# A change to a kernel

A Trainium2 kernel in raw Bass. Each change is traced through the code before it is run; then its result is given, and at the end why.

## The inputs

From the reference program:

~~~python
kernel_name = 'mk_conv_preact_d4_conv_nchw128_r4_88e4a0'
~~~

The reference program's inputs, by name, type and shape:

~~~text
x: float32 [16, 32, 32, 32]
L0_conv_router_w: float32 [128, 8]
L0_conv_w1: float32 [8, 128, 512]
L0_conv_w2: float32 [8, 256, 128]
L1_conv_w_om: float32 [27, 32, 3, 3]
L1_conv_b_om: float32 [27]
L1_conv_w: float32 [32, 32, 3, 3]
L1_conv_b: float32 [32]
L1_conv_gamma: float32 [32]
L1_conv_beta: float32 [32]
L1_conv_bn_mean: float32 [32]
L1_conv_bn_var: float32 [32]
L2_conv_W_enc: float32 [32, 256]
L2_conv_b_enc: float32 [256]
L2_conv_log_dt: float32 [256]
L2_conv_A_log_real: float32 [256, 4]
L2_conv_A_imag: float32 [256, 4]
L2_conv_C_real: float32 [256, 4]
L2_conv_C_imag: float32 [256, 4]
L2_conv_D: float32 [256]
L2_conv_W_glu: float32 [256, 512]
L2_conv_b_glu: float32 [512]
L2_conv_ln_gamma: float32 [256]
L2_conv_ln_beta: float32 [256]
L2_conv_W_dec: float32 [256, 32]
L2_conv_b_dec: float32 [32]
L3_conv_dw_w: float32 [32, 1, 7, 7]
L3_conv_dw_b: float32 [32]
L3_conv_ln_g: float32 [32]
L3_conv_ln_b: float32 [32]
L3_conv_w1: float32 [128, 32]
L3_conv_b1: float32 [128]
L3_conv_w2: float32 [32, 128]
L3_conv_b2: float32 [32]
L3_conv_ls: float32 [32]
~~~

## The kernel

This version passes the check below. Parts that the changes do not touch are left out, as marked.

~~~python
from contextlib import ExitStack
import numpy as np
import concourse.bass as bass
from concourse import mybir
B, C, H, W = 16, 32, 32, 32
P = 128
GI = P // C
NS = B // GI
HW = H * W
HALF = 512
EPS = 1e-5
PT = 2
NE = 8
HID = 256
TOK = (H // PT) * (W // PT)
D0 = C * PT * PT
# ... lines 17 to 25 left out
NT = HW // P
# ... lines 27 to 32 left out
JJ = 4
# ... lines 34 to 37 left out
GROUPS = (((0, 1), (2, 3)),) * 3 + (((0, 1), (2,), (3,)),)
# ... lines 39 to 42 left out
def sums(s):
    bunches = {0: ((0,), (1,), (2, 3)), NS - 1: GROUPS[NS - 1]}.get(s, ((0, 1), (2, 3)))
    return [(images, n) for images in bunches for n in range(2)]
def summed(s, m):
    return sum(len(sums(i)) for i in range(s)) + m
def tiles(s):
    return [(g, n * NJ + j, m) for m, (images, n) in enumerate(sums(s)) for j in range(NJ) for g in images]
TILES = [tiles(s) for s in range(NS)]
def last_tile(s, m):
    return max(t for t, tile in enumerate(TILES[s]) if tile[2] == m)
def place_in(s, m, g):
    images = sums(s)[m][0]
    return images.index(g) if len(images) > 1 else m % 2
def used(a, u):
    return sum(len(units(i)) // PAIR * (PAIR - 1) for i in range(a)) + u // PAIR * (PAIR - 1) + u % PAIR + 1
def pieces(a):
    return ((0, 2), (2, NJ), (NJ, NT)) if a == 0 else ((0, NJ), (NJ, NT))
# ... lines 60 to 64 left out
FOLDED = NS - 1
PARTS = FOLDED + len(GROUPS[NS - 1])
FINAL = (NS - 1, len(GROUPS[NS - 1]) - 1)
# ... lines 68 to 71 left out
def width(s):
    return HALF if s < FOLDED else frows(s) * W
def folded_in(s):
    return sum(folds(i) for i in range(FOLDED, s + 1))
def group_of(s):
    return min(s, FOLDED)
def halves(s):
    return range(2) if s < FOLDED else range(1)
def images_of(s):
    return ALL if s < FOLDED else GROUPS[FOLDED][s - FOLDED]
def nth(s, n):
    return 2 * min(s, FOLDED) + max(s - FOLDED, 0) + n
PE_TAPS = (3, 3, 11, 0, 16, 24)
READY = max(PE_TAPS[FOLDED:])
# ... lines 86 to 94 left out
    at, out = 0, {}
# ... lines 96 to 106 left out
CONSTS, NCONST = columns([
    ("ident", P), ("image_row", GI * KK), ("mean32", P), ("mean256", C),
# ... lines 109 to 118 left out
class Banks:
# ... lines 120 to 122 left out
        for name, bank in plan:
# ... lines 124 to 133 left out
    def read(self, eng, *name):
        b, k = self.where[name]
        eng.wait_ge(self.free[b], FROM + k + 1)
# ... lines 137 to 143 left out
    def wait(self, n=None):
# ... lines 145 to 183 left out
        self.at = {}
    def next(self, banks):
        k = self.at.get(banks, 0)
        self.at[banks] = k + 1
        return banks[k % len(banks)]
def bank_plan():
    plan, turns = [], Turns()
    for step in range(-1, NS + 1):
        alone = step <= 0
        third = (5, 6, 7) if step < NS - 1 else (5, 6, 7, 0, 1, 2)
        def use(banks, *names):
            plan.extend((name, turns.next(banks)) for name in names)
        for kind, *k in order(step):
# ... lines 197 to 200 left out
            elif kind == "l0_gates":
                use(small, ("turned", k[0]))
            elif kind == "l0_unit":
# ... lines 204 to 208 left out
            elif kind == "s4d":
                use(head, *(("turned_k", i) for i in range(3)))
            elif kind == "decoder":
                use(head, ("colmean",), ("constant",))
            elif kind == "l1_conv":
                use(head, *(("omc", k[0], n) for n in k[1]))
            elif kind == "l1_om":
                use(head, *(("om", k[0], n) for n in k[1]))
            elif kind == "l1_table":
                use(head, ("table", *k))
            elif kind == "turn":
                use((3,), ("sampled", *k))
            elif kind == "dcn":
                use((3,), ("dcn", *k))
            elif kind == "l2_y":
                use(third, ("y", *k))
            elif kind == "l2_g":
                use(third, ("gb", *k), ("ga", *k))
            elif kind == "l2_z":
                use(third, ("z", *k))
            elif kind == "l2_close":
                use(third, *((x, *k) for x in ("mu", "sq", "dec")))
            elif kind == "l3_head" and PE_TAPS[k[0]]:
                use(third if k[0] <= FOLDED else (4,) if k[0] < PARTS - 1 else (3,), *(("tap", k[0], n) for n in halves(k[0])))
            elif kind == "l3_sum":
                use(third, *(("mu3", k[0], n) for n in halves(k[0])))
            elif kind == "l3_center":
                use(third, *(("sq3", k[0], n) for n in halves(k[0])))
            elif kind == "l3_mlp":
# ... lines 238 to 242 left out
def head_a(a):
    parts = [("l1_norm", a)]
    if a == 0:
        parts += [("l1_rows", a)]
        for n in range(len(pieces(a))):
            parts += [(kind, a, (n,)) for kind in ("l1_conv", "l1_om", "l1_index", "l1_share")]
        return parts
    if a < SPLIT:
        parts += [("l1_conv", a, (0,)), ("l1_table", a, 0), ("l1_table", a, 1), ("l1_om", a, (0,)), ("l1_index", a, (0,))]
        parts += [("l1_table", a, t) for t in range(2, TPARTS)]
        parts += [("l1_share", a, (0,)), ("l1_conv", a, (1,)), ("l1_om", a, (1,)), ("l1_index", a, (1,))]
        return parts + [("l1_share", a, (1,))]
    parts += [("l1_conv", a, (0, 1)), ("l1_table", a, 0), ("l1_om", a, (0, 1)), ("l1_table", a, 1)]
    parts += [("l1_index", a, (0, 1)), ("l1_table", a, 2), ("l1_share", a, (0, 1))]
    return parts + [("l1_table", a, t) for t in range(3, TPARTS)]
def order_b(s):
    parts = []
    for t in range(NT * GI + 1):
        if t:
            parts.append((t, "turn", s, t - 1))
            m = TILES[s][t - 1][2]
            if t - 1 == last_tile(s, m):
                parts.append((t, "dcn", s, m))
        if t < NT * GI:
# ... lines 267 to 270 left out
    parts, due = [("l2_y", s, cs[0], d) for d in range(NB2)], []
# ... lines 272 to 281 left out
def order_l3(s):
    parts = [("l3_head", s)]
# ... lines 284 to 291 left out
    return parts + [(kind, s, n) for n in halves(s) for kind in ("l3_mlp", "l3_add")]
WEIGHT = dict(l2_y=3.5, l2_g=3.5, l2_z=1, l2_close=3, l0_unit=2.6, tap=1.4, pe_tap=1, l3_sum=4, l3_center=4, l3_scale=3,
              l3_mlp=6, l1_conv=8)
def spread(parts, places):
    out, parts = [], list(parts)
    for lo, hi, n in places:
        some, parts = parts[:n], parts[n:]
        total, at = sum(WEIGHT.get(x[0], 1) for x in some), 0
# ... lines 300 to 303 left out
    assert not parts
    return out
def heads(s):
    return [("l0_head", s), ("l0_spread", s), ("l0_route", s)]
def laid(step):
    g = PL.__getitem__
    last = NS - 1
    parts = order_b(step)
    def put(more, *places):
        nonlocal parts
        parts += spread(more, places if len(places) > 1 else [(*places[0], len(more))])
    if step == 0:
        put(units_a(1), (0, g("u1")))
        put([("l0_collect", 1), ("l0_shares", 2)], (g("u1"), g("u1") + .2))
        put([("l0_tail", 1)] + head_a(1), (g("t1"), g("h1")))
        put(units_a(2), (g("u2"), g("c2")))
        put([("l0_collect", 2)], (g("c2"), g("c2") + .1))
        put([("l0_tail", 2)] + head_a(2), (g("t2"), g("h2")))
        put([("decoder",)], (g("h2") + .1, g("h2") + .2))
        put(heads(1), (max(g("r3"), g("h2") + .2), max(g("u3"), g("h2") + .7)))
        put(units_a(3), (max(g("u3"), g("h2") + .7), g("c30")))
    if step in (1, 2):
        a = last_pass(step + 1)
        put(units_a(a), (max(0, g("route2") - 31.8), max(g("ub"), g("route2") - 31), 4), (g("ub"), g("uc"), 7), (g("uc"), g("c3"), len(units_a(a)) - 11))
    if step < last:
        a = last_pass(step + 1)
        o = "" if step else "0"
        put([("l0_collect", a)], (g("c3" if step else "c30") + .1, g("c3" if step else "c30") + .2))
        put([("l0_tail", a)] + head_a(a), (g("tail" + o), g("tail" + o) + .3, 2), (g("tail" + o) + .9, g("headend" + o), len(head_a(a)) - 1))
    if step < last - 1:
        at = max(g("route"), g("headend" + o) + .1)
        put(heads(step + 2), (at, at + .1, 1), (at + .1, at + .2, 1), (max(g("route2"), at + .3), max(g("route2"), at + .3) + .1, 1))
    def layer3(s, lo, hi):
        put(order_l3(s), (lo, lo + .5, 1), (lo + .5, hi - 2.5, K7 * K7), (hi - 2, hi + .8, 7))
    z = "z" if step == last else ""
    if step:
        free = max(0, (g("a0end") if step == 1 else g("aend")) - 31.6)
        put([("l2_head", step - 1, 1)], (max(g("bhead"), free), max(g("bhead"), free) + .1))
        put(sum(order_l2(step - 1, 1, 2), []), (max(g(z + "bstart"), free + .5), g(z + "bend")))
        layer3(step - 1, g(z + "bend"), g(z + "cend"))
    z = z if step else "0"
    h, lo, hi = ("a0head", "a0start", "a0end") if step == 0 else (z + "ahead", z + "astart", z + "aend")
    put([("l2_head", step, 0)], (g(h), g(h) + .1))
    put(sum(order_l2(step, 0, 1), []), (g(lo), g(hi)))
    if step == last:
        put([("l2_head", last, 1)], (g("zchead"), g("zchead") + .1))
        put(order_l3(FOLDED)[:g("cut")], (g("zaend") + 1, 32))
        put(sum(order_l2(last, 1, 2), []), (g("zcstart"), g("zcstop")))
    return [(step * NT * GI + t, *x) for t, *x in parts]
ENTIRE = []
def order(step):
    g = PL.__getitem__
# ... lines 356 to 363 stand in the diff
        return [x[1:] for x in ENTIRE if step * NT * GI <= x[0] < (step + 1) * NT * GI]
    end = NS * NT * GI
    third, fourth = order_l3(FOLDED), order_l3(FOLDED + 1)
    taps, ends = third[g("cut"):-5], third[-5:]
    some = [(-.9, "l2_head", last, 2)] + spread(taps, [(-.5, g("b1"), len(taps))])
    some += [(g("e3") + i * g("d3"), *x) for i, x in enumerate(ends)]
    taps, ends = fourth[1:-5], fourth[-5:]
    some += [(g("c0"), *fourth[0])] + spread(taps, [(g("c1"), g("c2"), len(taps))])
    some += [(g("e4") + i * g("d4"), *x) for i, x in enumerate(ends)]
    fifth = order_l3(PARTS - 1)
    taps, ends = fifth[1:-5], fifth[-5:]
    some += [(g("f0"), *fifth[0])] + spread(taps, [(g("f1"), g("f2"), len(taps))])
    some += [(g("f3") + i * g("d5"), *x) for i, x in enumerate(ends)]
    second = sum(order_l2(last, 2, 3), [])
    some += spread(second, [(0, g("last2"), len(second))])
    some = [x for x in ENTIRE if x[0] >= end] + [(end + 1 + x[0], *x[1:]) for x in some]
    return [x[1:] for x in sorted(some, key=lambda x: x[0])]
def build(nc, x, w1, w2, w_enc, params, consts, weights, places, out):
    x_v = x.rearrange("(s b) c h w -> (b c) s (h w)", s=NS)
    out_v = out.rearrange("(s b) c h w -> (b c) s (h w)", s=NS)
    table = nc.dram_tensor("corner_table", (2 * GI * TROWS, 2 * C), F32, kind="Internal").ap()
    corners = table
    gates = nc.dram_tensor("gate_of_token", (8 * NE, P), F32, kind="Internal").ap()
    with ExitStack() as ctx:
        def sb(name, shape, dt=F32):
            return ctx.enter_context(nc.sbuf_tensor(name, shape, dt))
        def sem(name):
            return ctx.enter_context(nc.semaphore(name))
        psum = [ctx.enter_context(nc.psum_tensor(f"bank{b}", [P, HALF], F32)) for b in range(8)]
        full = [sem(f"bank{b}_full") for b in range(8)]
        free = [sem(f"bank{b}_free") for b in range(8)]
        B0 = B1 = B2 = Banks(full, free, bank_plan())
        par = sb("par", [P, NPARAM])
        cst = sb("cst", [P, NCONST])
        wts = sb("wts", [P, NWEIGHT])
        w1_sb = sb("w1_sb", [P, NE, 4, P])
        w2_sb = sb("w2_sb", [P, NE, 2, P])
        wenc = sb("wenc", [P, DM])
        def prm(name):
            a, b = PARAMS[name]
            return par[:, a:b]
        def con(name):
            a, b = CONSTS[name]
            return cst[:, a:b]
        def wt(name):
            a, b = WEIGHTS[name]
            return wts[:, a:b]
        ident = con("ident")
        w_om = wt("w_om").rearrange("p (k m) -> p k m", k=KK)
        w_dcn = wt("w_dcn").rearrange("p (b m) -> p b m", b=3)
        w_glu = wt("w_glu").rearrange("p (k m) -> p k m", k=NB2)
        w1_3 = wt("w1_3").rearrange("p (g m) -> p g m", g=GI)
        X = sb("X", [P, NS, HW])
# ... lines 417 to 434 left out
        patches = xn0[:, :].rearrange("p (a b n) -> p a b n", a=PT, b=PT)
        xpad = sb("xpad", [P, PADLEN])
        bb = sb("bb", [P, NT, OMC])
        NK = GI * KK
        NXY = 2 * NK
        cw = [sb(f"cw{i}", [P, NT, NK, 4]) for i in range(2)]
        oms = [t[:, :, :, :].rearrange("p t k a -> p (t k a)")[:, 0:NT * OMC].rearrange("p (t m) -> p t m", t=NT)
# ... lines 442 to 450 left out
        fl = sb("fl", [P, NT, 2 * NK])
        fi = fl[:, :, :].bitcast(I32)
        fr = sb("fr", [P, NT, 2 * NK])
        mk, mk1 = (xg[:, i, 0:NT * NK].rearrange("p (t k) -> p t k", t=NT) for i in range(2))
        idx = [sb(f"idx{i}", [P, NT, NK], U32) for i in range(2)]
# ... lines 456 to 471 left out
        wk = sb("wk", [P, JJ, NB2, P])
# ... lines 473 to 477 left out
        def xn2(s):
            return xn2s[1 if s == NS - 1 else 0]
# ... lines 480 to 491 left out
        at = 2 * nv + NB2 * LM * C
# ... lines 493 to 515 left out
        at = READY * P + (H // GI + K7 - 1) * PW3
# ... lines 517 to 525 left out
        def ya_(s):
            return ya if s < FOLDED else ya_f[s - FOLDED]
        def yc_(s, n):
            return yc[:, n * HALF:(n + 1) * HALF] if s < FOLDED else yc_f[:, 0:width(s)] if s < PARTS - 1 else yc_l
        def ysq_(s, n):
            return ysq[:, n * HALF:(n + 1) * HALF] if s < FOLDED else ysq_f[:, 0:width(s)] if s < PARTS - 1 else ysq_l
        def hg_(s):
            return (hg_f if FOLDED <= s < PARTS - 1 else hg)[:, :, 0:width(s)]
        def t3_(s, n):
            return t3[n][:, :] if s < FOLDED else ya_f[s - FOLDED][:, 1]
        def diag_(s, t):
            if s >= FOLDED:
# ... lines 538 to 543 left out
        def window(s, t, n=None):
            if s >= FOLDED:
                return (xp3_fv, xp3_mv, xp3_lv)[s - FOLDED][:, t // K7:t // K7 + frows(s), t % K7:t % K7 + W]
            y0, rows_ = (0, H) if n is None else (n * (H // 2), H // 2)
            return xp3_v[:, y0 + t // K7:y0 + t // K7 + rows_, t % K7:t % K7 + W]
        names = """x0_in x_in par_in wts_in w_in0 w_in1 table_zero zeros_set exp_done a_inv eps_set s1_std
            s4_done wg_done k_there dec_there
            var_ready0 var_ready1 var_ready2 var_ready3 std_ready0 std_ready1 std_ready2 std_ready3
            xn0_ready xp_in o_in max_ready exp_ready gate_ready gate_out patch_ready he_used
# ... lines 553 to 556 left out
            shift_ready u_there shift3_ready strips_set strip_there ready_set""".split()
        S = {n: sem(n) for n in names}
# ... lines 559 to 561 left out
        x_fold_in = [sem(f"x_fold_in{i}") for i in range(PARTS - FOLDED)]
# ... lines 563 to 573 left out
        def span(a, halves):
            images = PASSES[a][1]
            lo, hi = pieces(a)[halves[0]][0], pieces(a)[halves[-1]][1]
            return halves[0], slice(lo, hi), slice(images[0] * KK, (images[-1] + 1) * KK)
        def summed_up(eng, s, n):
            if PE_TAPS[s]:
                B2.read(eng, "tap", s, n)
            else:
                eng.wait_ge(S["y3_ready"], sum(len(halves(i)) for i in range(s) if not PE_TAPS[i]) + n + 1)
# ... lines 583 to 589 left out
        def spread_patches(eng, s, images):
            for dy in range(PT):
                eng.wait_ge(S["xn0_ready"], s * PT + dy + 1)
                for dx in range(PT):
                    for g in images:
                        at = (dy * PT + dx) * C
                        eng.dma_start(xp[at:at + C, g], patches[g * C:(g + 1) * C, dy, dx]).then_inc(S["xp_in"], 16)
        def collect_patches(eng, a, images, halves_):
            for i in range(len(bunches(a))):
                B0.read(eng, "out", a, i)
            for g in images:
                i = [i for i, bunch in enumerate(bunches(a)) if g in bunch][0]
                k = (g - bunches(a)[i][0]) * TOK
                for dy in halves_:
                    for dx in range(PT):
                        at = (dy * PT + dx) * C
                        eng.dma_start(patches[g * C:(g + 1) * C, dy, dx], oT[i][at:at + C, k:k + TOK])\
                           .then_inc(S["o_in"], 16)
        def run(eng, parts, end=None):
            for step in range(-1, NS + 1):
# ... lines 610 to 615 left out
        def _(sp):
            sp.dma_start(X[:, 0], x_v[:, 0]).then_inc(S["x0_in"], 16)
            sp.dma_start(par[:, :], params).then_inc(S["par_in"], 16)
            sp.dma_start(cst[:, :], consts).then_inc(S["par_in"], 16)
# ... lines 620 to 623 left out
            def loads():
# ... lines 625 to 627 left out
                sp.dma_start(X[:, 1:NS], x_v[:, 1:NS]).then_inc(S["x_in"], 16)
# ... lines 629 to 639 left out
            def l0_gates(a):
                B0.read(sp, "turned", a)
# ... lines 642 to 644 left out
                sp.dma_start(gates, turned(a)).then_inc(S["gate_out"], 16)
# ... lines 646 to 648 left out
                sp.wait_ge(S["gate_out"], 16 * (a - SPLIT + 2 if a else 1))
                l0_shares(a)
            def l0_shares(a):
# ... lines 652 to 664 left out
            def l0_collect(a):
                collect_patches(sp, a, PASSES[a][1], range(PT) if a else (0,))
            def l1_rows(a):
# ... lines 668 to 672 left out
            def l1_table(a, t):
                s, images = PASSES[a]
                if a < SPLIT:
                    B0.read(sp, "table", a, t)
# ... lines 677 to 681 left out
                if t == 0 and s > 1:
                    sp.wait_ge(S["smp_ready"], FROM + (s - 1) * NT * GI)
                B0.read(sp, "table", a, t)
                for q in tiles_of(t):
                    sp.dma_start(tables[s % 2, q], tb[:, t % TRING, q % 2]).then_inc(table_out[t % TRING], 16)
            def l2_head(s, i):
# ... lines 688 to 692 left out
                for g in GROUPS[s][i]:
                    for j in range(JJ):
                        sp.dma_start(u4[j * C:(j + 1) * C, g, LM + j:LM + j + HW],
                                     xn2(s)[g * C:(g + 1) * C, :]).then_inc(u_in[g], 16)
            def l3_head(s):
                if s < FOLDED:
# ... lines 699 to 701 left out
                if s < PARTS - 1:
                    sp.wait_ge(S["xp3_ready"], s + 1)
                else:
                    sp.wait_ge(S["x2_added"], FROM + closed(NS, 0))
                for n in range(folds(s) if s < PARTS - 1 else 0):
                    at = n * frows(s) * PW3
                    to = (xp3_f, xp3_m)[s - FOLDED][n * many:(n + 1) * many, 0:(frows(s) + K7 - 1) * PW3]
                    sp.dma_start(to, xp3[r, at:at + (frows(s) + K7 - 1) * PW3]).then_inc(S["fold_in"], 16)
                for n in range(folds(s)):
                    sp.dma_start(x_f[s - FOLDED][n * many:(n + 1) * many], X[r, FOLDED, n * width(s):(n + 1) * width(s)])\
                      .then_inc(x_fold_in[s - FOLDED], 16)
            def l3_add(s, n):
                sp.wait_ge(S["x3_ready"], nth(s, n) + 1)
                if s >= FOLDED:
                    many = P // folds(s)
                    for i in range(folds(s)):
                        sp.dma_start(out_v[rows(images_of(s)), FOLDED, i * width(s):(i + 1) * width(s)],
                                     x_f[s - FOLDED][i * many:(i + 1) * many]).then_inc(S["out_done"], 16)
# ... lines 720 to 722 left out
            run(sp, dict(l0_spread=l0_spread, l0_gates=l0_gates, l0_shares=l0_shares, l0_unit=l0_unit, l0_collect=l0_collect, l1_rows=l1_rows, l1_table=l1_table, l2_head=l2_head, l3_head=l3_head, l3_add=l3_add))
            sp.wait_ge(S["out_done"], 16 * (2 * FOLDED + folded_in(PARTS - 1)))
        @block.gpsimd
        def _(pool):
# ... lines 727 to 766 left out
            for _ in range(6):
# ... lines 768 to 829 left out
            def sample(s, t):
# ... lines 831 to 837 left out
                elif t == 0:
# ... lines 839 to 847 left out
                if s or t >= GRING:
                    pool.wait_ge(S["smp_ready"], FROM + s * NT * GI + t - GRING + 1)
# ... lines 850 to 855 left out
            pool.wait_ge(S["smp_ready"], FROM + NS * NT * GI)
            pool.memset(xp3_l, 0.0).then_inc(S["strips_set"], 1)
            for i in range(READY):
                t = K7 * K7 - READY + i
                pool.tensor_scalar(ready[:, i], ident, prm("dw")[:, t:t + 1], None, ALU.mult).then_inc(S["ready_set"], 1)
        @block.scalar
        def _(act):
# ... lines 863 to 878 left out
            act.activation(std[:, 0:1], prm("l1_var"), ACT.Sqrt, bias=epst[:, :]).then_inc(S["s1_std"], 1)
            def s4d():
# ... lines 881 to 901 left out
            def l0_unit(a, u):
# ... lines 903 to 910 left out
                elif u >= 2:
                    act.wait_ge(S["he_used"], used(a, u - 2))
                elif a and u == 0:
# ... lines 914 to 919 left out
            def l0_collect(a):
                l0_result(a, len(bunches(a)) - 1)
                if a == 0:
                    collect_patches(act, a, PASSES[a][1], range(1, PT))
            def l1_conv(a, halves):
                for n in halves:
# ... lines 926 to 945 left out
            def l1_index(a, halves):
                h, ts_, ks = span(a, halves)
# ... lines 948 to 950 left out
            def turn(s, t):
                g, j, m = TILES[s][t]
                B1.filled(act, "sampled", s, t)
                if t == 0 and s:
                    B1.filled(act, "dcn", s - 1, len(sums(s - 1)) - 1)
                elif m and j % NJ == 0:
                    B1.filled(act, "dcn", s, m - 1)
                act.activation(st[:, place_in(s, m, g), :, j % NJ * P:(j % NJ + 1) * P],
                               psum[3][:, 0:3 * P].rearrange("p (k n) -> p k n", k=3), ACT.Copy).then_inc(free[3], 1)
            def dcn(s, m):
                r = rows(sums(s)[m][0])
                b = B1.bank("dcn", s, m)
                B1.filled(act, "dcn", s, m)
                act.activation(psum[b][r, :], psum[b][r, :], ACT.Relu, bias=bi1[r, :], scale=sc1[r, :])\
                   .then_inc(S["relu_done"], 1)
            def l2_head(s, i):
                root(2, heads_done(s, i) + 1, GROUPS[s][i])
                if (s, i) == FINAL:
# ... lines 969 to 972 left out
                    for j in range(2, JJ):
                        act.activation(u4[j * C:(j + 1) * C, g, LM + j:LM + j + HW], X[r, s], ACT.Identity,
                                       bias=shift[r, 0:1], scale=rs[r, 2:3]).then_inc(S["u_there"], 1)
            def l3_head(s):
                root(3, s + 1, images_of(s))
                if s == PARTS - 1:
# ... lines 979 to 981 left out
                    for n in range(2, GI):
                        to, have = strip_of(n)
                        act.activation(to, X[r, FOLDED].rearrange("p (h w) -> p h w", w=W)[:, have], ACT.Identity,
# ... lines 985 to 992 left out
            def l2_g(s, c, d):
                if c:
                    B2.read(act, "z", s, c - 1, d)
# ... lines 996 to 1003 left out
            def l2_z(s, c, d):
                B2.read(act, "z", s, c, d)
                if c >= GI:
                    B2.filled(act, "sq", s, close_of(s, c - GI))
                elif s:
# ... lines 1009 to 1016 left out
            def l2_end(s, q):
                r = both(s, q)
                B2.read(act, "sq", s, q)
# ... lines 1020 to 1022 left out
            def pe_tap(s, t):
                if s >= FOLDED:
# ... lines 1025 to 1030 left out
                act.activation(diag_(s, t), ident, ACT.Copy, scale=prm("dw")[:, t:t + 1])\
                   .then_inc(S["diag_ready"], 1)
            def l3_center(s):
                for n in halves(s):
                    B2.read(act, "mu3", s, n)
                    act.activation(ysq_(s, n), yc_(s, n), ACT.Square).then_inc(S["ysq_ready"], 1)
                for n in halves(s):
# ... lines 1038 to 1040 left out
                for n in halves(s):
                    B2.read(act, "sq3", s, n)
                    act.activation(ysq_(s, n), ysq_(s, n), ACT.Exp, scale=-0.5).then_inc(S["rstd3_ready"], 1)
            def l3_scale(s):
                for n in halves(s):
# ... lines 1046 to 1061 left out
            run(act, dict(s4d=s4d, l0_head=lambda s: root(0, s + 1), l0_spread=l0_spread, l0_route=l0_route,
                          l0_unit=l0_unit, l0_collect=l0_collect, l1_norm=lambda a: root(1, a + 1, PASSES[a][1]), l1_conv=l1_conv, l1_table=l1_table,
                          l1_index=l1_index, turn=turn, dcn=dcn, l2_head=l2_head, l2_y=l2_y, l2_g=l2_g, l2_z=l2_z,
# ... lines 1065 to 1067 left out
        def _(dve):
# ... lines 1069 to 1081 left out
            dve.wait_ge(S["s1_std"], 1)
# ... lines 1083 to 1090 left out
            def decoder():
# ... lines 1092 to 1105 left out
                B0.read(dve, "colmean")
                B0.read(dve, "constant")
            def load_conv():
                dve.wait_ge(S["wts_in"], 48)
                dve.wait_ge(S["x_in"], 16)
                ch.did(tt(bb[:, :, :], bb[:, :, :], prm("b_om").unsqueeze(1).to_broadcast([P, NT, OMC]), ALU.add))
# ... lines 1112 to 1121 left out
            def l0_head(s):
                mean, r = norm(s, 0, s + 1)
                grid = X[:, s].rearrange("p (h a w b) -> p a b h w", h=H // PT, a=PT, b=PT)
                for dy in range(PT):
                    ts(patches[:, dy].rearrange("p b (h w) -> p b h w", h=H // PT), grid[:, dy], mean, r,
                       ALU.subtract, ALU.mult).then_inc(S["xn0_ready"], 1)
            def l0_route(s):
# ... lines 1129 to 1134 left out
                B0.read(dve, "router", s)
# ... lines 1136 to 1167 left out
            def l0_unit(a, u):
# ... lines 1169 to 1173 left out
                B0.read(dve, "gate", a, u)
# ... lines 1175 to 1178 left out
            def l0_tail(a):
                s, images = PASSES[a]
                r = rows(images)
                xv = X[r, s].rearrange("p (h a w b) -> p h a b w", a=PT, b=PT, w=W // PT)
                dve.wait_ge(S["o_in"], sum(len(PASSES[i][1]) for i in range(a + 1)) * PT * PT * 16)
                for dy in range(PT):
                    xd = xv[:, :, dy].rearrange("p h b w -> p b h w")
                    ch.did(tt(xd, xd, patches[r, dy].rearrange("p b (h w) -> p b h w", h=H // PT), ALU.add))
# ... lines 1187 to 1198 left out
            def l1_rows(a):
# ... lines 1200 to 1206 left out
            def l1_om(a, halves):
                h, tt_, ks = span(a, halves)
                for n in halves:
# ... lines 1210 to 1214 left out
                for n in halves:
                    B0.read(dve, "om", a, n)
                pos = own(a, om(a)[:, tt_, 0:NXY], 2)
                ts(pos, pos, 0.0, float(H + 1), ALU.max, ALU.min).then_inc(S["om_ready"], 1)
            def l1_index(a, halves):
                h, at, ks = span(a, halves)
# ... lines 1221 to 1238 left out
            def l1_share(a, halves):
                h, at, ks = span(a, halves)
# ... lines 1241 to 1251 left out
            def sample(s, t):
                g, j, m = TILES[s][t]
                i = t % GRING
                dve.wait_ge(gathered[i], (s * (NT * GI // GRING) + t // GRING + 1) * 16 * KK)
                rows = gt[:, i].rearrange("p k a c -> p (k a) c")
                images, n = sums(s)[m]
# ... lines 1258 to 1262 left out
                at = (j % NJ * len(images) + images.index(g)) * KK * 4
# ... lines 1264 to 1268 left out
                if t >= 2:
                    B1.filled(dve, "sampled", s, t - 2)
                elif s:
                    B1.filled(dve, "sampled", s - 1, NT * GI + t - 2)
                tt(sm[:, t % 2, 0:KK * C].rearrange("p (k c) -> p k c", k=KK), gt[:, i, :, 0], gt[:, i, :, 1],
                   ALU.add).then_inc(S["smp_ready"], 1)
            def dcn(s, m):
                images, n = sums(s)[m]
# ... lines 1277 to 1279 left out
                b = B1.bank("dcn", s, m)
                tt(xh, xh, psum[b][r, :], ALU.add).then_inc(free[b], 1)
            def l2_head(s, i):
                r = rows(GROUPS[s][i])
                images = GROUPS[s][i]
                n = max(m for m, (some, half) in enumerate(sums(s)) if some[-1] <= images[-1])
                B1.read(dve, "dcn", s, n)
                mean, rstd = norm(s, 2, heads_done(s, i) + 1, images)
                if (s, i) == FINAL:
# ... lines 1289 to 1291 left out
                    for j in range(2):
                        ts(u4[j * C:(j + 1) * C, g, LM + j:LM + j + HW], X[r, s], mean, rstd, ALU.subtract, ALU.mult)\
                            .then_inc(S["u_there"], 1)
                    return
                if s < NS - 1:
                    if s or i:
                        B2.filled(dve, "sq", *((s, i - 1) if i else (s - 1, len(GROUPS[s - 1]) - 1)))
                    for g in images if s else ():
                        dve.wait_ge(u_in[g], FROM + s * 16 * JJ)
                ts(xn2(s)[r, :], X[r, s], mean, rstd, ALU.subtract, ALU.mult).then_inc(S["u_ready"], 1)
            def l2_g(s, c, d):
                B2.read(dve, "ga", s, c, d)
                stt(out=tg[:, d], in0=tg[:, d], scalar=1.0, in1=ae[:, d], op0=ALU.add, op1=ALU.mult)\
                    .then_inc(S["glu_done"], 1)
            def l2_z(s, c, d):
# ... lines 1307 to 1311 left out
                elif s:
# ... lines 1313 to 1318 left out
            def l2_var(s, q):
# ... lines 1320 to 1322 left out
                B2.read(dve, "mu", s, q)
                tt(var2[r, :], psum[b][r, :], musq[r, :], ALU.subtract).then_inc(free[b], 1)
            def l2_end(s, q):
# ... lines 1326 to 1334 left out
                B2.read(dve, "dec", s, q)
                stt(out=x1, in0=var2[r, :], scalar=dconst[r, 0:1], in1=x1, op0=ALU.add, op1=ALU.add)\
                    .then_inc(S["x2_added"], 1)
            def l3_head(s):
                r, at = rows(images_of(s)), group_of(s)
                dve.wait_ge(S["x2_added"], FROM + (closed(s + 1, 0) if s < FOLDED else closed(at, s - FOLDED + 1)))
                mean, rstd = norm(at, 3, s + 1, images_of(s))
                if s == PARTS - 1:
# ... lines 1343 to 1353 left out
            def tap(s, t):
# ... lines 1355 to 1358 left out
                if t == 0:
                    if s < FOLDED:
                        dve.wait_ge(S["xp3_ready"], s + 1)
                    elif s < PARTS - 1:
# ... lines 1363 to 1366 left out
                elif t == 1:
                    op = ts(y, win, weight, None, ALU.mult)
                else:
                    if last[a]:
                        ch.wait(last[a])
                    op = stt(out=y, in0=win, scalar=weight, in1=y, op0=ALU.mult, op1=ALU.add)
                last[a] = ch.did(op)
            def l3_sum(s):
                y = ya_(s)
                ch.wait()
                if not PE_TAPS[s]:
                    for n in halves(s):
                        h = slice(n * width(s), (n + 1) * width(s))
                        tt(y[:, 0, h], y[:, 0, h], y[:, 1, h], ALU.add).then_inc(S["y3_ready"], 1)
                    return
                ch.then(tt(y[:, 0], y[:, 0], y[:, 1], ALU.add))
                for n in halves(s):
                    h = slice(n * width(s), (n + 1) * width(s))
                    B2.filled(dve, "tap", s, n)
                    b = B2.bank("tap", s, n)
                    tt(y[:, 0, h], y[:, 0, h], psum[b][:, 0:width(s)], ALU.add).then_inc(free[b], 1)
            def l3_center(s):
                for n in halves(s):
                    h = slice(n * width(s), (n + 1) * width(s))
                    B2.filled(dve, "mu3", s, n)
                    summed_up(dve, s, n)
                    b = B2.bank("mu3", s, n)
                    tt(yc_(s, n), ya_(s)[:, 0, h], psum[b][:, 0:width(s)], ALU.subtract).then_inc(free[b], 1)
            def l3_scale(s):
                for n in halves(s):
                    dve.wait_ge(S["rstd3_ready"], nth(s, n) + 1)
                    B2.read(dve, "mu3", s, n)
                    tt(yc_(s, n), yc_(s, n), ysq_(s, n), ALU.mult).then_inc(S["yz_ready"], 1)
            def l3_add(s, n):
                B2.read(dve, "mlp", s, n)
                if s < FOLDED:
                    xh = X[:, s, n * HALF:(n + 1) * HALF]
                else:
                    xh = x_f[s - FOLDED]
                    dve.wait_ge(x_fold_in[s - FOLDED], 16 * folds(s))
                tt(xh, xh, t3_(s, n), ALU.add).then_inc(S["x3_ready"], 1)
            def restart():
                ch.restart()
                last[:] = 0, 0
            run(dve, dict(load_conv=load_conv, decoder=decoder, l0_head=l0_head, l0_route=l0_route,
                          l0_gates=l0_gates, l0_gated=l0_gated, l0_unit=l0_unit, l0_tail=l0_tail, l1_norm=l1_norm, l1_rows=l1_rows, l1_om=l1_om, l1_index=l1_index, l1_share=l1_share,
                          sample=sample, dcn=dcn, l2_head=l2_head, l2_g=l2_g, l2_z=l2_z, l2_var=l2_var,
                          l2_end=l2_end, l3_head=l3_head, tap=tap, l3_sum=l3_sum, l3_center=l3_center,
                          l3_scale=l3_scale, l3_add=l3_add), end=restart)
        @block.tensor
        def _(pe):
            mm = pe.matmul
# ... lines 1419 to 1424 stand in the diff
                w_dec = wt("w_dec").rearrange("p (d c) -> p d c", d=NB2)
                pe.wait_ge(S["wg_done"], 1)
                b = B0.bank("colmean")
                B0.vacant(pe, "colmean")
                for d in range(NB2):
                    op = mm(psum[b][:, 0:C], con("mean256")[:, 0:1].to_broadcast([P, P]), wg2[:, d], start=d == 0,
                            stop=d == NB2 - 1)
                op.then_inc(full[b], 1)
                b = B0.bank("constant")
                B0.vacant(pe, "constant")
                for d in range(NB2):
                    for g in range(GI):
                        op = mm(psum[b][g * C:(g + 1) * C, 0:1], w_dec[:, d], prm("ln2_b")[:, d:d + 1], start=d == 0,
                                stop=d == NB2 - 1)
                op.then_inc(full[b], 1)
            def s4d():
                pe.wait_ge(S["s4_done"], 1)
                for t in range(JJ):
                    b = B0.bank("turned_k", t // 2)
                    if t % 2 == 0:
                        B0.vacant(pe, "turned_k", t // 2)
                    for d in range(NB2):
                        op = pe.transpose(psum[b][:, (t % 2 * NB2 + d) * P:(t % 2 * NB2 + d + 1) * P],
                                          kw[:, d, t * JJ:(t + 1) * JJ].rearrange("p j s -> p (j s)"), ident)
                    if t % 2:
                        op.then_inc(full[b], 1)
                b = B0.bank("turned_k", 2)
                B0.vacant(pe, "turned_k", 2)
                for d in range(NB2):
# ... lines 1454 to 1465 stand in the diff
                B0.vacant(pe, "turned", a)
                pe.transpose(psum[b][0:8 * NE, 0:P], gate[:, :, :].rearrange("p t e -> p (t e)"), ident)\
                  .then_inc(full[b], 1)
            def l0_h(a, u):
                images, e, h = units(a)[u]
                w = len(images) * TOK
                if a == 0 and u in (0, NE):
                    pe.wait_ge(S[f"w_in{u // NE}"], 32)
# ... lines 1474 to 1479 stand in the diff
                mm(psum[b][:, 0:w], w1_sb[:, e, h], xg[:, u // 2 % 2, 0:w], start=True, stop=True).then_inc(full[b], 1)
            def l0_out(a, u):
                images, e, h = units(a)[u]
                w = len(images) * TOK
                B0.read(pe, "value", a, u)
                first, last = u % PAIR == 0, u % PAIR == PAIR - 1
                if first:
                    B0.vacant(pe, "out", a, u // PAIR)
                mm(psum[2][:, 0:w], w2_sb[:, e, h], he[:, u % 2, 0:w], start=first, stop=last)\
                    .then_inc(full[2] if last else S["he_used"], 1)
            def l1_table(a, t):
                pe.wait_ge(S["xpad_ready"], a + 1)
                B0.vacant(pe, "table", a, t)
                b = B0.bank("table", a, t)
                for side in range(2):
                    for q in tiles_of(t):
                        at, to = q * P + side * PW, (side * 2 + q % 2) * P
# ... lines 1497 to 1502 stand in the diff
                    b = B0.bank("omc", a, n)
                    lo, hi = pieces(a)[n]
                    for k in range(KK):
                        y0, y1 = lo * (P // W) + k // 3, hi * (P // W) + k // 3
                        op = mm(psum[b][0:OMC, 0:(hi - lo) * P], w_om[:, k],
                                xpad_v[:, y0:y1, k % 3:k % 3 + W], start=k == 0, stop=k == KK - 1)
                    op.then_inc(full[b], 1)
            def l1_om(a, halves):
                for n in halves:
                    B0.read(pe, "omc", a, n)
                    B0.vacant(pe, "om", a, n)
                    b = B0.bank("om", a, n)
                    lo, hi = pieces(a)[n]
                    for t in range(hi - lo):
                        at = (lo + t) * P
                        op = pe.transpose(psum[b][:, t * OMC:(t + 1) * OMC], omt[0:OMC, at:at + P],
                                          ident[0:OMC, 0:OMC])
                    op.then_inc(full[b], 1)
            def turn(s, t):
                pe.wait_ge(S["smp_ready"], FROM + s * NT * GI + t + 1)
                B1.vacant(pe, "sampled", s, t)
# ... lines 1524 to 1529 stand in the diff
                images, n = sums(s)[m]
                for t in range(last_tile(s, m) - len(images) + 1, last_tile(s, m) + 1):
                    B1.read(pe, "sampled", s, t)
                for k in range(3):
                    for g in images:
# ... lines 1535 to 1543 stand in the diff
                B2.vacant(pe, "y", s, c, d)
                b = B2.bank("y", s, c, d)
                for t in range(JJ):
                    at = LM + n * HALF - JJ * t
                    op = mm(psum[b][:, :], wk[:, t, d], u4[:, g, at:at + HALF], start=t == 0,
                            stop=t == JJ - 1 and n > 0)
                if n == 0:
                    op = mm(psum[b][:, 0:LM], corr[:, d], ident[0:LM, 0:LM], start=False, stop=True)
                op.then_inc(full[b], 1)
            def l2_g(s, c, d):
                B2.read(pe, "y", s, c, NB2 - 1)
                B2.read(pe, "y", s, c, 0)
                for kind, col in (("gb", DM), ("ga", 0)):
                    name = (kind, s, c, d)
                    B2.vacant(pe, *name)
                    for k in range(NB2):
                        op = mm(psum[B2.bank(*name)][:, :], w_glu[:, k, col + d * P:col + (d + 1) * P],
                                yg[:, c % 2, k], start=k == 0, stop=k == NB2 - 1)
                    op.then_inc(full[B2.bank(*name)], 1)
            def l2_z(s, c, d):
                n, g = unit(s, c)
                b = B2.bank("z", s, c, d)
                B2.vacant(pe, "z", s, c, d)
                r, at = slice(d * C, (d + 1) * C), LM + d + n * HALF
                mm(psum[b][:, :], wenc[r, d * P:(d + 1) * P], u4[r, g, at:at + HALF], start=True, stop=True)\
                    .then_inc(full[b], 1)
            def l2_close(s, q):
                cs = closing(s, q)
                pe.wait_ge(S["sq_ready"], (s * 8 + cs[-1] + 1) * NB2)
                B2.read(pe, "z", s, cs[-1], NB2 - 1)
                for kind, weight, src in (("mu", None, rb), ("sq", None, sqb), ("dec", wdp, rb)):
                    b = B2.bank(kind, s, q)
                    B2.vacant(pe, kind, s, q)
                    for d in range(NB2):
                        for c in cs:
                            g = strip(s, c)
                            lhs = weight[:, d] if weight is not None else con("mean256")[:, 0:C]
                            op = mm(psum[b][g * C:(g + 1) * C, :], lhs, src[:, slot(s, c), d], start=d == 0,
                                    stop=d == NB2 - 1)
                    op.then_inc(full[b], 1)
            def pe_tap(s, t):
                many = PE_TAPS[s]
                i = t - (K7 * K7 - many)
                if i == 0:
                    if s < FOLDED:
                        pe.wait_ge(S["xp3_ready"], s + 1)
                    elif s < PARTS - 1:
                        pe.wait_ge(S["fold_in"], 16 * folded_in(s))
                    else:
                        pe.wait_ge(S["strip_there"], GI)
                    for n in halves(s):
                        B2.vacant(pe, "tap", s, n)
                if s < FOLDED:
                    pe.wait_ge(S["diag_ready"], sum(PE_TAPS[:s]) + i + 1)
                else:
                    pe.wait_ge(S["ready_set"], t - (K7 * K7 - READY) + 1)
                for n in halves(s):
                    op = mm(psum[B2.bank("tap", s, n)][:, 0:width(s)], diag_(s, t), window(s, t, n),
                            start=i == 0, stop=i == many - 1)
                    if i == many - 1:
                        op.then_inc(full[B2.bank("tap", s, n)], 1)
# ... lines 1605 to 1610 stand in the diff
                    B2.vacant(pe, "mu3", s, n)
# ... lines 1612 to 1629 stand in the diff
                    B2.read(pe, "hid", s, n, g)
                for g in range(GI):
                    op = mm(psum[b][g * C:(g + 1) * C, 0:width(s)], wt("w2_3"), hg_(s)[:, g], start=True, stop=True)
                op.then_inc(full[b], 1)
            def l0_unit(a, u):
                if u < len(units(a)):
                    l0_h(a, u)
                if u:
                    l0_out(a, u - 1)
            run(pe, dict(load_conv=load_conv, s4d=s4d, decoder=decoder, l0_route=l0_route,
                         l0_gates=l0_gates, l0_unit=l0_unit, l1_conv=l1_conv, l1_om=l1_om, l1_table=l1_table, turn=turn, dcn=dcn,
                         l2_y=l2_y, l2_g=l2_g, l2_z=l2_z, l2_close=l2_close, pe_tap=pe_tap, l3_sum=l3_sum,
                         l3_center=l3_center, l3_mlp=l3_mlp))
def shape_constants():
    c = np.zeros((P, NCONST), np.float32)
    def put(name, a):
        lo, hi = CONSTS[name]
        c[:, lo:hi] = a.reshape(P, hi - lo)
    put("ident", np.eye(P, dtype=np.float32))
    put("image_row", np.broadcast_to(np.repeat(np.arange(GI) * TROWS, KK).astype(np.float32), (P, GI * KK)))
    put("mean32", np.kron(np.eye(GI), np.full((C, C), 1.0 / C)).astype(np.float32))
    put("mean256", np.full((P, C), 1.0 / DM, np.float32))
    put("rank", np.broadcast_to(np.arange(NE, 0, -1).astype(np.float32), (P, NE)))
    return c
def tap_places():
    base = np.zeros((P, NT, 3, GI, KK), np.float32)
    p, t, k = np.arange(P)[:, None, None], np.arange(NT)[None, :, None], np.arange(KK)[None, None, :]
    base[:, :, 0] = (t * (P // W) + p // W + k // 3)[:, :, None]
    base[:, :, 1] = (p % W + k % 3 + 0 * t)[:, :, None]
    return base.reshape(P, NT * OMC)
def lay_out(a):
    f = {n: np.asarray(v) for n, v in a.items()}
    L0, L1, L2, L3 = (f"L{i}_conv_" for i in range(4))
    def patch(w, axis):
        w = np.moveaxis(w, axis, 0)
        w = w.reshape((C, PT, PT) + w.shape[1:])
        w = np.moveaxis(w, 0, 2)
        return np.moveaxis(w.reshape((D0,) + w.shape[3:]), 0, axis)
    w1 = patch(f[L0 + "w1"], 1).transpose(1, 0, 2).reshape(P, NE * 4 * P)
    w2 = patch(f[L0 + "w2"], 2).reshape(NE, 2, P, D0).transpose(2, 0, 1, 3).reshape(P, NE * 2 * P)
    params = np.zeros((P, NPARAM), np.float32)
    def put(name, v):
        lo, hi = PARAMS[name]
        params[:, lo:hi] = v.reshape(P, hi - lo)
    def by_image(v):
        return np.concatenate([v.reshape(C, -1)] * GI, axis=0)
    def by_state(v):
        return v.reshape(NB2, P, -1).transpose(1, 0, 2)
    for name, src in (("l1_b", L1 + "b"), ("l1_gamma", L1 + "gamma"), ("l1_beta", L1 + "beta"),
                      ("l1_mean", L1 + "bn_mean"), ("l1_var", L1 + "bn_var"), ("b_dec", L2 + "b_dec"),
                      ("dw_b", L3 + "dw_b"), ("ln3_g", L3 + "ln_g"), ("ln3_b", L3 + "ln_b"),
                      ("b2", L3 + "b2"), ("ls", L3 + "ls"), ("dw", L3 + "dw_w")):
        put(name, by_image(f[src]))
# ... lines 1683 to 1729 left out
~~~

## The check

Each version is built for the chip and then run in the instruction-level simulator with its race detector on. The run must end, and the outputs must be finite and agree with the reference within bounds. A version can fail by a data race, a semaphore race, a deadlock, NaN or inf, wrong values, a read of memory that it has not written, or a refusal by the build. The simulator fills memory that was never written with NaN and refuses most reads of bytes that still belong to an earlier tile.

## Change 1, to the kernel above

~~~diff
--- before.py
+++ after.py
@@ -356,8 +356,8 @@
     last = NS - 1
     if step < 0:
         parts = heads(0) + units_a(0) + [("load_conv",), ("l0_collect", 0), ("l0_tail", 0)] + head_a(0)
-        at = parts.index(("l1_rows", 0))
-        return parts[:at] + [("s4d",), parts[at], ("l0_shares", 1)] + parts[at + 1:]
+        at, later = parts.index(("l1_rows", 0)), parts.index(("l1_conv", 0, (1,)))
+        return parts[:at + 1] + [("l0_shares", 1)] + parts[at + 1:later] + [("s4d",)] + parts[later:]
     if not ENTIRE:
         ENTIRE.extend(sorted(sum((laid(s) for s in range(NS)), []), key=lambda x: x[0]))
     if step < NS:
@@ -1419,6 +1419,9 @@
             for started in full + free + [S["diag_used"]]:
                 pe.sem_inc(started, FROM)
             pe.wait_ge(S["par_in"], 32)
+            def keep(bank, n):
+                for _ in range(n):
+                    mm(psum[bank][:, 0:2 * P], ident, cst[:, 0:2 * P], start=True, stop=True)
             def load_conv():
                 pe.wait_ge(S["wts_in"], 48)
             def decoder():
@@ -1454,12 +1457,20 @@
                     op = pe.transpose(psum[b][0:LM, d * P:(d + 1) * P], cor[:, d], ident)
                 op.then_inc(full[b], 1)
             def l0_route(s):
+                if s == 0:
+                    pe.wait_ge(S["s1_std"], 1)
+                    keep(3, 15)
+                    for i in range(1, GI * PT * PT):
+                        pe.wait_ge(S["xp_in"], i * 16)
+                        keep(3, 1)
                 pe.wait_ge(S["xp_in"], (s + 1) * GI * PT * PT * 16)
                 B0.vacant(pe, "router", s)
                 for t in range(8):
                     op = mm(psum[2][:, t * NE:(t + 1) * NE], xp[:, t // 2, t % 2 * P:(t % 2 + 1) * P],
                             prm("router"), start=True, stop=True)
                 op.then_inc(full[2], 1)
+                if s == 0:
+                    keep(3, 16)
             def l0_gates(a):
                 b = B0.bank("turned", a)
                 pe.wait_ge(S["gate_ready"], PASSES[a][0] + 1)
@@ -1474,6 +1485,10 @@
                 b = B0.bank("gate", a, u)
                 B0.vacant(pe, "gate", a, u)
                 mm(psum[b][:, 0:w], w1_sb[:, e, 2 + h], tokens(xpf, images), start=True, stop=True).then_inc(full[b], 1)
+                if (a, u) == (0, 0):
+                    keep(3, 6)
+                    pe.wait_ge(S["gate_out"], 16)
+                    keep(3, 10)
                 b = B0.bank("value", a, u)
                 pe.wait_ge(S["patch_ready"], shares_done(a, u // 2) + 1)
                 B0.vacant(pe, "value", a, u)
@@ -1497,6 +1512,14 @@
                         op = pe.transpose(psum[b][:, to:to + P], xpad[:, at:at + P], ident)
                 op.then_inc(full[b], 1)
             def l1_conv(a, halves):
+                if (a, halves) == (0, (0,)):
+                    keep(3, 13)
+                    for i in range(1, PT * PT + 1):
+                        pe.wait_ge(S["o_in"], i * 16)
+                        keep(3, 2)
+                    keep(3, 6)
+                    pe.wait_ge(S["std_ready1"], 1)
+                    keep(3, 3)
                 pe.wait_ge(S["xpad_ready"], a + 1)
                 for n in halves:
                     B0.vacant(pe, "omc", a, n)
@@ -1524,6 +1547,8 @@
                 for k in range(3):
                     op = pe.transpose(psum[3][:, k * P:(k + 1) * P], sm[:, t % 2, k * P:(k + 1) * P], ident)
                 op.then_inc(full[3], 1)
+                if (s, t) == (NS - 1, NT * GI - 1):
+                    keep(4, 12)
             def dcn(s, m):
                 B1.vacant(pe, "dcn", s, m)
                 b = B1.bank("dcn", s, m)
@@ -1535,9 +1560,16 @@
                         op = mm(psum[b][g * C:(g + 1) * C, :], w_dcn[:, k], st[:, place_in(s, m, g), k], start=k == 0,
                                 stop=k == 2)
                 op.then_inc(full[b], 1)
+                if (s, m) == (NS - 1, len(sums(s)) - 1):
+                    B1.read(pe, "dcn", s, m)
+                    keep(3, 18)
             def l2_y(s, c, d):
                 n, g = unit(s, c)
                 if n == 0 and (s, g) == (FINAL[0], GROUPS[FINAL[0]][FINAL[1]][0]):
+                    if d == 0:
+                        for i in range(1, JJ):
+                            pe.wait_ge(S["u_there"], i)
+                            keep(3, 2)
                     pe.wait_ge(S["u_there"], JJ)
                 elif n == 0:
                     pe.wait_ge(u_in[g], FROM + (s + 1) * 16 * JJ)
@@ -1605,6 +1637,8 @@
                 if i < many - 1 and s < FOLDED:
                     op.then_inc(S["diag_used"], 1)
             def l3_sum(s):
+                if FOLDED <= s < PARTS - 1:
+                    keep(3, 6)
                 for n in halves(s):
                     summed_up(pe, s, n)
                     b = B2.bank("mu3", s, n)
@@ -1612,18 +1646,26 @@
                     mm(psum[b][:, 0:width(s)], con("mean32"), ya_(s)[:, 0, n * width(s):(n + 1) * width(s)], start=True, stop=True)\
                         .then_inc(full[b], 1)
             def l3_center(s):
+                if s == FOLDED:
+                    keep(3, 7)
+                elif s == PARTS - 1:
+                    keep(4, 2)
                 for n in halves(s):
                     pe.wait_ge(S["ysq_ready"], nth(s, n) + 1)
                     b = B2.bank("sq3", s, n)
                     B2.vacant(pe, "sq3", s, n)
                     mm(psum[b][:, 0:width(s)], con("mean32"), ysq_(s, n), start=True, stop=True).then_inc(full[b], 1)
             def l3_mlp(s, n):
+                if s == PARTS - 1:
+                    keep(4, 14)
                 pe.wait_ge(S["yn_ready"], nth(s, n) + 1)
                 for g in range(GI):
                     b = B2.bank("hid", s, n, g)
                     B2.vacant(pe, "hid", s, n, g)
                     r = slice(g * C, (g + 1) * C)
                     mm(psum[b][:, 0:width(s)], w1_3[r, g], yc_(s, n)[r, :], start=True, stop=True).then_inc(full[b], 1)
+                if s >= FOLDED:
+                    keep(3 if s == FOLDED else 4, 9 if s == FOLDED else 5)
                 b = B2.bank("mlp", s, n)
                 B2.vacant(pe, "mlp", s, n)
                 for g in range(GI - 3, GI):
~~~

### Trace

1. Hunks in diff order.
- `order`: in step -1, `("s4d",)` moves from before `l1_rows` to before `("l1_conv", 0, (1,))`. `l0_shares(1)` stays right after `l1_rows`. `bank_plan` follows.
- `keep(bank, n)`: n PE matmuls into `psum[bank][:, 0:256]`, reading `cst[:, 0:256]`, with no increment.
- `l0_route(0)`: waits on `s1_std` and on `xp_in` at 16..240; bank 3.
- `l0_h(0,0)`: wait on `gate_out`; bank 3.
- `l1_conv(0,(0,))`: waits on `o_in` at 16..64 and on `std_ready1`; bank 3.
- `turn(3,31)`: bank 4.
- Last `dcn`: `B1.read`, then bank 3.
- `l2_y` of FINAL: `u_there` at 1..3; bank 3.
- `l3_sum`, `l3_center`, `l3_mlp`: banks 3 and 4.

2. Is the operand of `keep` legal and written? `ident` is 128 columns, `image_row` is GI*KK = 36 and `mean32` is 128, so columns 0 to 255 exist. `pe.wait_ge(S["par_in"], 32)` precedes every call, and `par_in` counts the two loads of `par` and `cst`, so 32 means both landed. The output is 256 fp32 columns, 1 KiB of one 2 KiB bank. The moving operand has 256 columns. These are legal.

3. Does `keep` disturb `has_written`? `start=True` clears the whole bank's bits, which matters only if another accumulation group is open in that bank. The Trainium skill's PSUM page says a second first matmul makes the first group overwrite its partial sum. The places to examine are `dcn` (three k steps in bank 3), `tap` 4 in bank 4 and `tap` 5 in bank 3.

4. Reorder. `head_a(0)` has `l1_norm`, `l1_rows`, then four kinds for n = 0, 1, 2, since `pieces(0)` has three entries. The index of `l1_conv, 0, (1,)` exists and lies after `l1_rows`. The slices `parts[:at+1]`, `parts[at+1:later]`, `parts[later:]` keep every part once. Every engine runs the same list, and the plan is made from it, so the fill and free counts of `turned_k` move together. PE's `s4d` still waits `s4_done`. Could scratch of `s4d` now share bytes with a later write? Lines 881 to 901 and the overlays are left out, so nothing is concluded there.

5. `l0_route(0)`. The wait `s1_std >= 1` is met by the ACT activation ahead of its parts, and nothing printed makes it wait for PE. The loop gives `xp_in` 16, 32, ..., 240, then the old wait for 256. `spread_patches` issues 2*2*4 = 16 transfers per s, so all values are reached. Bank 3's printed users are `sampled` and `dcn` from step 0 and later `tap` 5; the `small` and `head` tuples are left out. The printed router output is `psum[2]`.

6. Are those partial waits a semaphore race? Sixteen transfers share `xp_in`, so 16 can be met by partial completions of several; the skill's DMA page says an intermediate count does not tell which bytes landed. After each one only `keep(3, 1)` runs, reading `cst`, and `xp` is read after the unchanged wait at 256. So no data hangs on the ambiguity. A detector that objects to ambiguity itself would object here; the printed code does not settle that. The doubt stays open.

7. `l0_h(0,0)`. The gate matmul increments `full[b]` first, then `keep(3,6)`, then `gate_out >= 16`. SP sends that after reading `turned` of pass 0, which PE produced in `l0_gates`. The value matmul already waits `patch_ready`, which needs the shared gates, so the wait adds no new dependency towards PE. Whether `gate` may lie in bank 3 is in left-out lines.

8. `l1_conv(0,(0,))`. `o_in` at 16, 32, 48, 64: pass 0 has at least one image, giving four or more transfers, so 64 is reached. They come from SP for dy 0 and ACT for dy 1, the same ambiguity as step 6, again with only `cst` read behind. `std_ready1 >= 1` belongs to `l1_norm(0)`, listed earlier. `xpad_ready` is kept, so the convolution's data is still guarded.

9. `turn(3,31)`: `keep(4,12)` comes after the transposes in bank 3 incremented `full[3]`. ACT now reads bank 3 while PE writes bank 4: different banks, no collision. PE has waited on `smp_ready` for the last tile. `tap` 4 goes to bank 4, but its parts are placed at `end + 1 + c1` while this turn stands at `end`; only a `c1` below -1 would invert that. The `PL` values are not printed.

10. Last `dcn`: the group has closed with `stop` at k = 2 and `op.then_inc(full[b], 1)`. ACT then rewrites the bank with Relu and DVE adds from it. A `keep(3, 18)` here without a wait would collide. `B1.read(pe, "dcn", s, m)` waits for `free[b]`, incremented by DVE's `tt(...)`. Both readers are done, because DVE's add is after the Relu. DVE's `dcn` stands in the same order list, so no cycle is seen.

11. `l2_y` for (3, image 3), d = 0: waits 1, 2, 3, then 4. DVE gives two increments and ACT two; JJ = 4 is reached. Bank 3 has been freed (step 10). `u4` is read only past the wait for all four, which closes the ordering of data; the partial counts share the doubt of step 6.

12. Layer 3. `l3_sum(3)` and `l3_center(3)` write bank 3 after the last `dcn` was read. `l3_mlp(3)` uses bank 3 and `l3_mlp(4)` uses bank 4, whose taps DVE added in `l3_sum(4)`; PE waits that through `summed_up`, in `l3_sum(4)`, earlier on its queue. `l3_center(5)` and `l3_mlp(5)` use bank 4 after it as well.

13. Could `keep(3, 6)` of `l3_sum(4)` fall inside the 24 taps of part 5 in bank 3? With `start=True` it would clobber all 256 columns. Part 5's taps lie between `f1` and `f2` and need the strips of image 3; `l3_sum(4)` lies at `e4`. Neither value is printed. The choice of bank 4 from `l3_mlp(4)` on is consistent with taps of part 5 starting after `l3_sum(4)`, without proving it.

14. Weighing. No printed line shows a certain fault. Two doubts remain: partial waits on shared semaphores, which guard no data, and the place of `l3_sum(4)` against the taps of part 5. The riskiest new access is `keep(3, 18)` after the last `dcn`, closed by `B1.read(pe, "dcn", s, m)`. The forecast is a pass, with a semaphore race as the nearest alternative.

Verdict before the run: it passes the check (chance of passing: 63 in 100).

### Result

The version failed with a semaphore race.

~~~text
SemaphoreRace: PE (I-10111) waits for semaphore $141 xp_in >= 16, which can be met by SP (I-62) (incremented it to 16) and also by Activation (I-4579) (incremented it to 96): on hardware the wait may pass after either.
~~~

## Trying a fix

Step 6 found this: PE I-10111 waits for `xp_in` >= 16, which SP I-62 (to 16) or Activation I-4579 (to 96) can meet. Partial `o_in` and two-engine `u_there` waits repeat it. Pacing needs ordered `xn0_ready`, full `o_in`, and `keep` before the existing `JJ` wait.

~~~diff
--- before.py
+++ after.py
@@ -1461,7 +1461,8 @@
                     pe.wait_ge(S["s1_std"], 1)
                     keep(3, 15)
-                    for i in range(1, GI * PT * PT):
-                        pe.wait_ge(S["xp_in"], i * 16)
-                        keep(3, 1)
+                    pe.wait_ge(S["xn0_ready"], 1)
+                    keep(3, 7)
+                    pe.wait_ge(S["xn0_ready"], 2)
+                    keep(3, 8)
                 pe.wait_ge(S["xp_in"], (s + 1) * GI * PT * PT * 16)
                 B0.vacant(pe, "router", s)
@@ -1514,9 +1515,7 @@
             def l1_conv(a, halves):
                 if (a, halves) == (0, (0,)):
-                    keep(3, 13)
-                    for i in range(1, PT * PT + 1):
-                        pe.wait_ge(S["o_in"], i * 16)
-                        keep(3, 2)
-                    keep(3, 6)
+                    keep(3, 19)
+                    pe.wait_ge(S["o_in"], len(PASSES[0][1]) * PT * PT * 16)
+                    keep(3, 8)
                     pe.wait_ge(S["std_ready1"], 1)
                     keep(3, 3)
@@ -1568,7 +1567,5 @@
                 if n == 0 and (s, g) == (FINAL[0], GROUPS[FINAL[0]][FINAL[1]][0]):
                     if d == 0:
-                        for i in range(1, JJ):
-                            pe.wait_ge(S["u_there"], i)
-                            keep(3, 2)
+                        keep(3, 6)
                     pe.wait_ge(S["u_there"], JJ)
                 elif n == 0:
~~~

`xn0_ready` is raised by DVE alone in its printed uses, in order, so counts 1 and 2 are unambiguous. The `o_in` wait now takes every transfer of pass 0, and pass 1 collects only after later PE matmuls. `u_there` keeps only its full wait. No bank or data wait changes. The risk is a fault hidden so far: bank 3 in left-out plan lines, the `std_ready1` or `gate_out` wait, scratch of the moved `s4d`, or part 5's taps around `l3_sum(4)`. Chance of passing: 77 in 100.

The patched version passed the check.

The patched version passed, so no reported race remains on `xp_in`. The message named only that semaphore; the `o_in` and `u_there` hunks rest on the same rule and no run tested them alone. The patch cures the fault, with all 48 `keep` matmuls of the edited lines retained. It gives up pacing them by single arrivals of `xp_in`, `o_in` and `u_there`. The patched version was not run on a chip.

## Why change 1 failed

The rule that decides the case stands behind the check's message: an increment that a wait did not count, and that can help to meet it in place of those that it did count, must be ordered after the wait, or after the increments that it did count. Both the SP and the Activation `run` dictionaries carry `l0_spread=l0_spread`, and no printed line orders one queue's transfers against the other's. Before the change, PE waited for all sixteen s = 0 transfers at 256, so their order did not matter.

Only the checker objects: `keep` reads just `cst`, guarded by `par_in` at 32, and `xp` is read after 256.

The trace in hindsight. Step 6 held the fault and let it go: "A detector that objects to ambiguity itself would object here; the printed code does not settle that." It weighed the partial count only by the data read behind it. The check names a semaphore race as a failure of its own, separate from a data race.

Step 6 also never named the issuers. `l0_spread=l0_spread` in the `run` calls of SP and Activation shows two queues on `xp_in`, while the loop's first wait asks for 16 of 256.

Steps 8 and 11 named two sources for `o_in` and `u_there` and passed them with the same excuse. Step 14's "No printed line shows a certain fault" is therefore false.

Step 13's separate doubt, `keep(3, 6)` in `l3_sum` against the taps of part 5, keeps its place and its 256 columns in the patched version, which passed, so no run showed it to be a fault.

To carry over. When a change adds a wait for part of a semaphore's total, list every increment of it, with its engine; if one that the wait does not count can help to meet it in place of those that it counts, and is ordered neither after the wait nor after the increments that it counts, this check fails it even when no data depends on the wait.
